# A change to a kernel

A Trainium2 kernel in raw Bass. Each change is traced through the code before it is run; then its result is given, and at the end why.

## The inputs

From the reference program:

~~~python
kernel_name = 'mk_xattn_ffn_d1_seqx_r8_02c0a2'
~~~

The reference program's inputs, by name, type and shape:

~~~text
x: float32 [4, 256, 128]
ctx_512: float32 [4, 64, 64]
L0_xattn_Wk: float32 [128, 128]
L0_xattn_bk: float32 [128]
L0_xattn_Wq: float32 [128, 128]
L0_xattn_bq: float32 [128]
L0_xattn_Wv: float32 [128, 128]
L0_xattn_bv: float32 [128]
L0_xattn_Wck: float32 [64, 128]
L0_xattn_bck: float32 [128]
L0_xattn_Wcq: float32 [128, 128]
L0_xattn_bcq: float32 [128]
L0_xattn_Wcv: float32 [64, 128]
L0_xattn_bcv: float32 [128]
L0_xattn_Wp: float32 [128, 128]
L0_xattn_bp: float32 [128]
L0_ffn_Wr: float32 [128, 32]
L0_ffn_br: float32 [32]
L0_ffn_Wg_s: float32 [128, 64]
L0_ffn_bg_s: float32 [64]
L0_ffn_Wu_s: float32 [128, 64]
L0_ffn_bu_s: float32 [64]
L0_ffn_Wd_s: float32 [64, 128]
L0_ffn_bd_s: float32 [128]
L0_ffn_Wg: float32 [32, 128, 64]
L0_ffn_bg: float32 [32, 64]
L0_ffn_Wu: float32 [32, 128, 64]
L0_ffn_bu: float32 [32, 64]
L0_ffn_Wd: float32 [32, 64, 128]
L0_ffn_bd: float32 [32, 128]
~~~

## The kernel

This version passes the check below. Parts that the changes do not touch are left out, as marked.

~~~python
from contextlib import ExitStack
import concourse.bass as bass
from concourse import mybir
F32 = mybir.dt.float32
F32R = mybir.dt.float32r
BF16 = mybir.dt.bfloat16
ACT = mybir.ActivationFunctionType
ALU = mybir.AluOpType
AX = mybir.AxisListType
P = 128
BATCH, SEQ, C = 4, 256, 128
CTX, CTX_C = 64, 64
HEADS, D = 16, 8
GROUP = 4
GROUPS = HEADS // GROUP
STEPS = BATCH * GROUPS
TOKENS = BATCH * SEQ
CTX_KEYS = BATCH * CTX
TILES = TOKENS // P
CHUNK = 512
CHUNKS = TOKENS // CHUNK
PARTS = 3
QUERY_PARTS, KEY_PARTS = (0, 1, 0), (0, 0, 1)
NORM_GROUPS = ((0, 2), (2, 4), (4, 8))
SHIFT_ROW = PARTS * GROUP * D
ROWS = SHIFT_ROW + GROUP
PART = GROUP * D
RING = 4
POOL_BLOCKS = 5
EXPERTS, TOP, INNER = 32, 8, 64
SPREADS = 4
SPREAD_UNITS = 4
PAIRS = EXPERTS // 2
UNITS = PAIRS + 1
SHARED = PAIRS
SCALE = float(1.0 / D ** 0.5)
LN_EPS = 1e-5
MASKED = -1e30
TINY = 1.37e-30
BIAS_GATE, BIAS_UP = 0, UNITS
BIAS_Q, BIAS_K, BIAS_CQ, BIAS_CK = range(2 * UNITS, 2 * UNITS + 4)
BIAS_ROWS = 2 * UNITS + 4
ORDER = ((1, BIAS_K), (0, BIAS_Q), (2, BIAS_CQ))
LEAD = 12
LAST = 4
WORK = ([(u, c) for c in range(CHUNKS) for u in range(LEAD)]
        + [(u, c) for u in range(LEAD, UNITS - LAST) for c in range(CHUNKS)]
        + [(u, c) for c in range(CHUNKS) for u in range(UNITS - LAST, UNITS)])
ITEMS = len(WORK)
assert WORK[-1][0] == SHARED
SLOTS = 6
ROUND_STEP = STEPS - SLOTS
FIRST_USE = {u: min(n for n, e in enumerate(WORK) if e[0] == u) for u in range(UNITS)}
ROUND_AT = {n: u for n, u in zip((2, 3, 4, 5, 6, 7, 14, 16, 18, 20, 22), range(SLOTS, UNITS))}
CHUNK_DONE = [max(n for n, e in enumerate(WORK) if e[1] == c) for c in range(CHUNKS)]
assert all(n < FIRST_USE[u] for n, u in ROUND_AT.items()) and len(ROUND_AT) == UNITS - SLOTS
B_NAT0, B_NATC, B_NAT1, B_ST, B_OUT, B_MISC = 0, 1, 2, 4, 6, 7
B_MAX = B_NAT1 + 1
B_GATE, B_UP, B_WIDE = 0, 2, 4
B_QKC, B_VALUE, B_BIAS, B_CK = 4, 7, 2, 3
B_CV = B_OUT
FIRST_BATCHES = 2
def build(nc, x, ctx, w, out):
    with ExitStack() as stack:
        def sb(name, shape, dt=F32, until=None):
            return (until or stack).enter_context(nc.sbuf_tensor(name, shape, dt))
        def sem(name):
            return stack.enter_context(nc.semaphore(name))
        psum = stack.enter_context(nc.psum_tensor("psum", [P, 8, CHUNK], F32))
# ... lines 70 to 88 left out
        w_r_lo = sb("w_r_lo", [P, EXPERTS], F32R)
        bias_rows = sb("bias_rows", [2 * UNITS, P])
        qkc_bias = sb("qkc_bias", [4, C])
        bias_cols = sb("bias_cols", [P, BIAS_ROWS])
# ... lines 93 to 131 left out
        with ExitStack() as attention:
# ... lines 133 to 140 left out
            spread_f = sb("spread_f", [P, SPREAD_UNITS, P], until=attention)
        w_late_hi = sb("w_late_hi", [P, UNITS - SLOTS, 3, P], F32R)
        w_late_lo = sb("w_late_lo", [P, UNITS - SLOTS, 3, P], F32R)
        gate = sb("gate", [P, 3, CHUNK])
        gated = sb("gated", [P, 3, CHUNK])
        hid = sb("hid", [P, 3, CHUNK])
        hid_hi = sb("hid_hi", [P, 3, CHUNK], F32R)
        hid_lo = sb("hid_lo", [P, 3, CHUNK], F32R)
        ffnT = sb("ffnT", [P, CHUNK])
        result = sb("result", [P, TILES, C])
# ... lines 151 to 187 left out
        ffn_lo = sem("ffn_lo")
        pool_lo_done = sem("pool_lo_done")
        v_chain = sem("v_chain")
        var_ready = sem("var_ready")
        x_normed = sem("x_normed")
        have_idents = sem("have_idents")
        w_qkv_split = sem("w_qkv_split")
        have_bias_cols = sem("have_bias_cols")
        have_ffn_bias = sem("have_ffn_bias")
        have_ctxT = sem("have_ctxT")
        ck_split = sem("ck_split")
        xT_split = sem("xT_split")
        qkc_split = sem("qkc_split")
        have_value = sem("have_value")
        have_cvalue = sem("have_cvalue")
        v_blocks_set = sem("v_blocks_set")
        a_blocks_set = sem("a_blocks_set")
        v_ckey_blocks_set = sem("v_ckey_blocks_set")
        a_ckey_blocks_set = sem("a_ckey_blocks_set")
        fill_set = sem("fill_set")
        have_neg_mean = sem("have_neg_mean")
        max_done = sem("max_done")
        normalized = sem("normalized")
        yT_split = sem("yT_split")
        x1_ready = sem("x1_ready")
        var2_ready = sem("var2_ready")
        x2_normed = sem("x2_normed")
        x2T_split = sem("x2T_split")
        w_r_split = sem("w_r_split")
        b_down_split = sem("b_down_split")
        logits_ready = sem("logits_ready")
        logits_guarded = sem("logits_guarded")
        weights_ready = sem("weights_ready")
        route_rounded = sem("route_rounded")
        route_ready = sem("route_ready")
        gated_done = sem("gated_done")
        hid_done = sem("hid_done")
        hid_lo_done = sem("hid_lo_done")
        last_hid = sem("last_hid")
        last_lo = sem("last_lo")
        result_ready = sem("result_ready")
        have_ctxT2 = sem("have_ctxT2")
        w_qkv_rounded = sem("w_qkv_rounded")
        ck_rounded = sem("ck_rounded")
        xT_rounded = sem("xT_rounded")
        qkc_rounded = sem("qkc_rounded")
        w_r_rounded = sem("w_r_rounded")
        b_down_rounded = sem("b_down_rounded")
        spread_copied = sem("spread_copied")
        ffn_rounded = sem("ffn_rounded")
        shift_placed = sem("shift_placed")
        exp_done = sem("exp_done")
        o_copied = sem("o_copied")
        yT_rounded = sem("yT_rounded")
        x2T_rounded = sem("x2T_rounded")
        exp_neg_ready = sem("exp_neg_ready")
        silu_ready = sem("silu_ready")
        routeT_ready = sem("routeT_ready")
        gate_done = sem("gate_done")
        hid_rounded = sem("hid_rounded")
        last_hi = sem("last_hi")
        ffnT_copied = sem("ffnT_copied")
        t_bias = sem("t_bias")
        t_ffn_bias = sem("t_ffn_bias")
        t_ctx = sem("t_ctx")
        m_ck = sem("m_ck")
        m_cv = sem("m_cv")
        t_x = sem("t_x")
        m_qkc = sem("m_qkc")
        m_v = sem("m_v")
        m_nat = sem("m_nat")
        t_max = sem("t_max")
        m_st = sem("m_st")
        m_out = sem("m_out")
        t_out = sem("t_out")
        t_y = sem("t_y")
        m_proj = sem("m_proj")
        t_x2 = sem("t_x2")
        m_router = sem("m_router")
# ... lines 267 to 269 left out
        m_wide = sem("m_wide")
        m_down = sem("m_down")
        t_ffn = sem("t_ffn")
        x_t = x.rearrange("a s c -> (a s) c").rearrange("(t p) c -> p t c", p=P)
        out_t = out.rearrange("a s c -> (a s) c").rearrange("(t p) c -> p t c", p=P)
        def row(v):
            return v.rearrange("(o n) -> o n", o=1)
        def bank(n, cols=CHUNK):
            return psum[:, n, 0:cols]
        def tokens(b, tile=None):
            lo = b * SEQ + (tile or 0) * P
            return slice(lo, lo + (SEQ if tile is None else P))
        TAIL = ("y_turn", "project", "x2_turn", "router")
# ... lines 283 to 288 left out
        for b in range(BATCH - 2):
            for n, name in enumerate(TAIL):
                tail_at.setdefault(4 * b + 6 + n, []).append((name, b))
            between_at[4 * b + 8] = [("norm", b)]
# ... lines 293 to 306 left out
        act_beside = {(0, "B"): [("x2_turn", 2)],
                      (2, "B"): [("router", 2)],
                      (2, "C"): [("y_turn", 3)],
                      (4, "B"): [("weights", 2)],
                      (5, "B"): [("norm", 3)],
                      (6, "B"): [("route_turn", 2)],
                      (6, "C"): [("x2_turn", 3)],
                      (8, "B"): [("router", 3)],
                      (9, "B"): [("weights", 3)],
                      (LEAD - 1, "B"): [("route_turn", 3)]}
        v_beside = {(0, "A"): [("turn_out", STEPS - 2)],
# ... lines 318 to 320 left out
                    (3, "C"): [("project", 3), ("stats", 3)],
                    (4, "A"): [("weights", 2)],
                    (5, "A"): [("weights_lo", 2)],
                    (7, "A"): [("x2_turn", 3)],
                    (7, "C"): [("router", 3)],
                    (8, "C"): [("top", 3), ("weights", 3)],
                    (9, "C"): [("weights_lo", 3)]}
        RSTD_ITEM = 4
        LAST_ITEM = ITEMS - 1
        POOL_LO = [*range(LEAD), LAST_ITEM - 2]
        VECTOR_LO = [n for n in range(LAST_ITEM) if n not in POOL_LO]
        def projected(b, n, half):
            if n == 0:
                return keys[:, half, tokens(b)]
            return queries[:, half, b, n - 1, :]
        def product_bank(b, n):
            if b < FIRST_BATCHES:
                return bank(B_QKC + n, SEQ)
            half = n % 2
            return psum[:, B_MISC, SEQ * half:SEQ * (half + 1)]
        def value_bank(b):
            half = b >= FIRST_BATCHES
            return psum[:, B_VALUE, SEQ * half:SEQ * (half + 1)]
        def turned_bank(i):
            return {STEPS - 4: B_NAT0, STEPS - 3: B_NATC, STEPS - 2: B_NAT1 + 1}.get(i, B_OUT)
        def hi_of(u):
            return w_ffn_hi[:, u, :, :] if u < SLOTS else w_late_hi[:, u - SLOTS, :, :]
        def lo_of(u):
            return w_ffn_lo[:, u, :, :] if u < SLOTS else w_late_lo[:, u - SLOTS, :, :]
        def lo_done(n):
            if n in POOL_LO:
                return pool_lo_done, POOL_LO.index(n) + 1
            return hid_lo_done, VECTOR_LO.index(n) + 1
        def routed(n):
            return sum(u != SHARED for u, _ in WORK[:n])
        def rows_of(n):
            return slice(INNER if WORK[n][0] == SHARED else 0, P)
        HALF = CHUNK // 2
        HALVES = (slice(0, HALF), slice(HALF, CHUNK))
        block = stack.enter_context(nc.Block())
        def rows_of_part(part):
            return slice(part, SHIFT_ROW, PARTS)
        def keys_of(b, g):
            if b == 0 and g:
                return pool_placed_k[g], 48
            return placed_k[b % 2][g], 48 * (b // 2 + (b % 2 == 1 or g == 0))
        def place_keys(eng, b, g, parts=range(PARTS)):
            mine = slice(PART * g, PART * (g + 1))
            for part in parts:
                half = KEY_PARTS[part]
                eng.dma_start(key_rows[rows_of_part(part), b % 2, g, :].bitcast(F32),
                              keys[mine, half, tokens(b)].bitcast(F32)).then_inc(keys_of(b, g)[0], 16)
        def place_queries(eng, b, g, parts=range(PARTS)):
            mine = slice(PART * g, PART * (g + 1))
            for part in parts:
                half = QUERY_PARTS[part]
                eng.dma_start(query_rows[rows_of_part(part), b % 2, g, :, :].bitcast(F32),
                              queries[mine, half, b, :, :].bitcast(F32)).then_inc(placed_q[b % 2][g], 16)
        def place_ctx_keys(eng, g):
            for part, half in enumerate(KEY_PARTS):
                eng.dma_start(ckey_rows[rows_of_part(part), g, :].bitcast(F32),
                              ckeys[PART * g:PART * (g + 1), half, :].bitcast(F32)).then_inc(placed_ck[g], 16)
        def key_block(i, j):
            b, g = divmod(i, GROUPS)
            return (key_blocks[0:ROWS, i % RING, j, :], key_rows[0:ROWS, b % 2, g, :].bitcast(F32),
                    head_mask[0:ROWS, j:j + 1])
        def first_blocks(i):
            if i < POOL_BLOCKS:
                return v_blocks_set, 2 * i + 2
            return pool_blocks_set, 2 * (i - POOL_BLOCKS) + 2
        def ckey_block(g, j):
            return (ckey_blocks[0:ROWS, g, :, j, :],
                    ckey_rows[0:ROWS, g, :].rearrange("p (b k) -> p b k", b=BATCH).bitcast(F32),
                    head_mask[0:ROWS, j:j + 1])
# ... lines 395 to 408 left out
        def load_unit(sp, u):
# ... lines 410 to 412 left out
            if u == SHARED:
                sp.dma_start(w_ffn[:, slot, 0, 0:INNER], w["Wg_s"]).then_inc(in_ffn[slot], 16)
                sp.dma_start(w_ffn[:, slot, 0, INNER:P], w["Wu_s"]).then_inc(in_ffn[slot], 16)
                sp.dma_start(w_ffn[INNER:P, slot, 2, :], w["Wd_s"]).then_inc(in_ffn[slot], 16)
                return
            for n, name in enumerate(("Wg", "Wu")):
# ... lines 419 to 423 left out
        def _(sp):
            def load_x(k):
                lo, hi = NORM_GROUPS[k]
                sp.dma_start(x_sb[:, lo:hi, :], x_t[:, lo:hi, :]).then_inc(in_x[k], 16)
            load_x(0)
            sp.dma_start(w_qkv[:, 1, :], w["Wk"]).then_inc(in_w_kq, 16)
            load_x(1)
            sp.dma_start(w_qkv[:, 0, :], w["Wq"]).then_inc(in_w_kq, 16)
            for name, r0 in (("bk", BIAS_K), ("bck", BIAS_CK)):
                sp.dma_start(qkc_bias[r0 - BIAS_Q:r0 - BIAS_Q + 1, :], row(w[name])).then_inc(in_k_bias, 16)
            sp.dma_start(w_qkv[:, 2, :], w["Wcq"]).then_inc(in_w_cqv, 16)
            sp.dma_start(w_qkv[:, 3, :], w["Wv"]).then_inc(in_w_cqv, 16)
            load_x(2)
            sp.dma_start(w_ctx[:, 1, :], w["Wcv"]).then_inc(in_w_cv, 16)
            for n, name in enumerate(("bv", "bcv")):
                sp.dma_start(b_wide[:, n, :], row(w[name]).to_broadcast([P, C])).then_inc(in_wide, 16)
            sp.wait_ge(bias_rows_set, 1)
            for name, r0 in (("bg", BIAS_GATE), ("bu", BIAS_UP)):
                sp.dma_start(bias_rows[r0:r0 + PAIRS, :],
                              w[name].rearrange("(p e) i -> p (e i)", e=2)).then_inc(in_small, 16)
            sp.dma_start(bias_rows[PAIRS:PAIRS + 1, 0:INNER], row(w["bg_s"])).then_inc(in_small, 16)
            sp.dma_start(bias_rows[BIAS_UP + PAIRS:BIAS_UP + UNITS, INNER:P], row(w["bu_s"])).then_inc(in_small, 16)
            sp.wait_ge(rows_set, 1)
            sp.wait_ge(qkc_rounded, 1)
            place_keys(sp, 0, 0, (0, 1))
            sp.wait_ge(qkc_split, 1)
            place_keys(sp, 0, 0, (2,))
            sp.wait_ge(qkc_split, 3)
            place_queries(sp, 0, 0, (1,))
            for g in range(1, GROUPS):
                place_queries(sp, 0, g)
            place_batch(sp, 1)
            sp.dma_start(w_qkv[:, 4, :], w["Wp"]).then_inc(in_w_p, 16)
            sp.dma_start(w_r[:, :], w["Wr"]).then_inc(in_router, 16)
            sp.wait_ge(b_down_set, 1)
            sp.dma_start(b_down[0:EXPERTS, :], w["bd"]).then_inc(in_down_bias, 16)
            sp.dma_start(b_down[EXPERTS:2 * EXPERTS, :], w["bd"]).then_inc(in_down_bias, 16)
            sp.dma_start(b_down[2 * EXPERTS:2 * EXPERTS + 1, :], row(w["bd_s"])).then_inc(in_down_bias, 16)
            sp.dma_start(b_wide[:, 2, :], row(w["bp"]).to_broadcast([P, C])).then_inc(in_bp, 16)
            sp.dma_start(b_r[:, :], row(w["br"]).to_broadcast([P, EXPERTS])).then_inc(in_router, 16)
            place_batch(sp, 2)
            for u in range(SLOTS // 2):
                load_unit(sp, u)
            place_batch(sp, 3)
            for u in range(SLOTS // 2, UNITS):
                load_unit(sp, u)
            for n, (first, end) in enumerate(((0, 4), (4, 6), (6, 8))):
                sp.wait_ge(result_ready, n + 1)
                sp.dma_start(out_t[:, first:end, :], result[:, first:end, :]).then_inc(stored, 16)
            sp.wait_ge(stored, 16 * 3)
        @block.gpsimd
        def _(pool):
            chained = [0]
            def chain(ins):
                chained[0] += 1
                ins.then_inc(g_chain, 1)
                pool.wait_ge(g_chain, chained[0])
# ... lines 481 to 489 left out
            def first_rstd(k):
                lo, hi = NORM_GROUPS[k]
                pool.wait_ge(var_ready, k + 1)
                pool.tensor_tensor(rstd[:, lo:hi], var_eps[:, lo:hi], minus_half[:, 0:hi - lo],
                                   ALU.pow).then_inc(have_rstd, 1)
# ... lines 495 to 520 left out
            def expand_ctx(g):
                pool.wait_ge(placed_ck[g], 48)
                for j in range(GROUP):
                    blocks, rows, mine = ckey_block(g, j)
                    pool.tensor_tensor(blocks, rows, mine.unsqueeze(2).to_broadcast([ROWS, BATCH, CTX]),
                                       ALU.mult).then_inc(pool_ckey_blocks_set, 1)
# ... lines 527 to 531 left out
            def add_bp(b):
                for t in (2 * b, 2 * b + 1):
                    ins = pool.tensor_tensor(x_sb[:, t, :], x_sb[:, t, :], b_wide[:, 2, :], ALU.add)
                ins.then_inc(have_x_bp, 1)
# ... lines 536 to 548 left out
            def split_unit(u):
                pool.wait_ge(ffn_rounded, u + 1)
                pool.tensor_tensor(lo_of(u), w_ffn[:, u % SLOTS, :, :], hi_of(u).bitcast(F32),
                                   ALU.subtract).then_inc(ffn_lo, 1)
            def add_y(i):
                b, g = divmod(i, GROUPS)
                pool.wait_ge(normalized, i + 1)
                if g == 0 and b >= 2:
                    pool.wait_ge(t_y, b - 1)
                pool.tensor_tensor(y_nat[:, b % 2, :, PART * g:PART * (g + 1)],
                                   o_norm[:, i % 2, 0:2 * PART].rearrange("p (t c) -> p t c", t=2),
                                   o_norm[:, i % 2, 2 * PART:4 * PART].rearrange("p (t c) -> p t c", t=2),
                                   ALU.add).then_inc(y_added, 1)
            def tail(name, b):
                if name == "project":
                    pool.wait_ge(var2_ready, b + 1)
                    pool.tensor_tensor(rstd[:, 2 * b:2 * b + 2], var_eps[:, 2 * b:2 * b + 2], minus_half[:, 0:2],
                                       ALU.pow).then_inc(have_rstd, 1)
                    pool.wait_ge(x2_normed, 2 * b + 2)
            def expand(i):
                pool.wait_ge(*keys_of(*divmod(i, GROUPS)))
                pool.wait_ge(m_st, 4 * (i - RING) + 4)
                for j in (0, 1):
                    blocks, rows, mine = key_block(i, j)
                    pool.tensor_tensor(blocks, rows, mine.to_broadcast([ROWS, SEQ]),
                                       ALU.mult).then_inc(pool_blocks_set, 1)
# ... lines 575 to 619 left out
            def lower_half(n):
                pool.wait_ge(hid_rounded, n + 1)
                if n >= 3:
                    pool.wait_ge(m_down, n - 2)
                pool.tensor_tensor(hid_lo[:, n % 3, :], hid[:, n % 3, :], hid_hi[:, n % 3, :].bitcast(F32),
                                   ALU.subtract).then_inc(pool_lo_done, 1)
            def last_norm():
                mine = slice(TILES - 2, TILES)
                pool.wait_ge(var2_ready, BATCH)
                chain(pool.tensor_tensor(rstd[:, mine], var_eps[:, mine], minus_half[:, 0:2], ALU.pow))
                chain(pool.tensor_tensor(minus_mean[:, :], moments[:, mine, 0], rstd[:, mine], ALU.mult))
                pool.tensor_tensor(neg_mean[:, mine], zeros[:, :], minus_mean[:, :], ALU.subtract).then_inc(have_rstd, 1)
# ... lines 632 to 644 left out
        def _(act):
# ... lines 646 to 649 left out
            def expand(i):
                b, g = divmod(i, GROUPS)
                if i == 0:
                    act.wait_ge(have_mask, 1)
                act.wait_ge(*keys_of(b, g))
                if i >= RING:
                    act.wait_ge(m_st, 4 * (i - RING) + 4)
                for j in (2, 3):
                    blocks, rows, mine = key_block(i, j)
                    act.activation(blocks, rows, ACT.Identity, scale=mine).then_inc(a_blocks_set, 1)
            def expand_ctx(g):
                act.wait_ge(placed_ck[g], 48)
                for j in (2, 3):
                    blocks, rows, mine = ckey_block(g, j)
                    act.activation(blocks, rows, ACT.Identity, scale=mine).then_inc(a_ckey_blocks_set, 1)
            def copy_hi(dst, src, done):
                act.copy(dst, src).then_inc(done, 1)
# ... lines 667 to 673 left out
            def round_x(b):
                act.wait_ge(t_x, b + 1)
                copy_hi(xT_hi[:, tokens(b)], bank(b % 2, SEQ), xT_rounded)
            def round_qkc(b, n):
                bias = ORDER[n][1]
                act.wait_ge(m_qkc, 3 * b + max(n, b >= FIRST_BATCHES) + 1)
                act.activation(projected(b, n, 0), product_bank(b, n), ACT.Identity,
                               bias=bias_cols[:, bias:bias + 1]).then_inc(qkc_rounded, 1)
# ... lines 682 to 701 left out
            def shift(i):
                b, g = divmod(i, GROUPS)
                act.wait_ge(t_max, i + 1)
                act.copy(query_rows[SHIFT_ROW:ROWS, b % 2, g, :, :],
                         psum[0:GROUP, B_MAX, :].rearrange("p (s n) -> p s n", s=2)).then_inc(shift_placed, 1)
            def exps(i, parts):
                if i >= 2:
                    act.wait_ge(m_out, i - 1)
                for c in parts:
                    act.wait_ge(m_st, 4 * i + c + 1)
                    act.activation(probs[:, i % 2, c, :], bank(B_ST + c % 2), ACT.Exp,
                                   scale=SCALE).then_inc(exp_done, 1)
            def copy_out(i):
                act.wait_ge(m_out, i + 1)
                if i >= 2:
                    act.wait_ge(t_out, i - 1)
                act.copy(o_sb[:, i % 2, :], bank(B_OUT)).then_inc(o_copied, 1)
            def round_unit(u):
                k = u % SLOTS
                act.wait_ge(in_ffn[k], 48 * (u // SLOTS + 1))
                act.copy(hi_of(u), w_ffn[:, k, :, :]).then_inc(ffn_rounded, 1)
            def tail(name, b):
                if name == "x_pair":
# ... lines 725 to 741 left out
            def tail_rest(name, b):
                if name == "router":
                    act.wait_ge(logits_ready, b + 1)
                    act.activation(exp_neg[:, :, :], logits[:, :, :], ACT.Exp, scale=-1.0).then_inc(exp_neg_ready, 1)
            def norm(t):
                act.activation(x1[:, t, :], x_sb[:, t, :], ACT.Identity, scale=rstd[:, t:t + 1],
                               bias=neg_mean[:, t:t + 1]).then_inc(x_normed, 1)
# ... lines 749 to 790 left out
            def left_over(n, slot):
                for name, b in act_beside.get((n, slot), ()):
                    if name == "router":
                        act.wait_ge(logits_ready, b + 1)
                        act.activation(logits[:, :, :], logits[:, :, :], ACT.Identity,
                                       bias=tiny[:, 0:1]).then_inc(logits_guarded, 1)
                        act.wait_ge(logits_guarded, b - 1)
                        act.activation(exp_neg[:, :, :], logits[:, :, :], ACT.Silu).then_inc(silu_ready, 1)
                    elif name == "weights":
                        act.wait_ge(weights_ready, b - 1)
                        act.wait_ge(t_route, b - 1)
                        for t in range(2):
                            act.activation(route[:, b % 2, t, 0:EXPERTS].bitcast(F32R), affinity[:, t, :],
                                           ACT.Identity, scale=r_top[:, t:t + 1]).then_inc(route_rounded, 1)
                    elif name == "norm":
                        act.wait_ge(have_rstd, len(NORM_GROUPS) + b + 1)
                        for t in range(2):
                            k = 2 * b + t
                            act.activation(x2_norm[:, t, :], x1[:, k, :], ACT.Identity, scale=rstd[:, k:k + 1],
                                           bias=neg_mean[:, k:k + 1]).then_inc(x2_normed, 1)
                    else:
                        tail(name, b)
# ... lines 813 to 825 left out
                tail(name, b)
            act.wait_ge(have_ffn_bias, 1)
            act.wait_ge(rows_landed, 1)
            act.activation(silu_table[:, 1:2], silu_table[:, 0:1], ACT.Silu)
            for n in range(ITEMS + 1):
                if n < ITEMS:
                    u, _ = WORK[n]
                    act.wait_ge(m_gate, n + 1)
                    if n >= 3:
                        if WORK[n - 3][0] == SHARED:
                            act.wait_ge(hid_done, n - 2)
                        else:
                            act.wait_ge(gated_done, routed(n - 2))
                    of = slice(0, INNER if u == SHARED else P)
                    for part in (slice(0, CHUNK),) if n < LAST_ITEM else HALVES:
                        act.activation(gate[rows_of(n), n % 3, part], psum[of, B_GATE + n % 2, part], ACT.Silu,
                                       bias=bias_cols[of, BIAS_GATE + u:BIAS_GATE + u + 1]).then_inc(gate_done, 1)
                if n == 0:
                    copy_out(STEPS - 1)
                left_over(n, "A")
                if 1 <= n <= LAST_ITEM:
                    act.wait_ge(hid_done, n)
                    if n >= 4:
                        act.wait_ge(m_down, n - 3)
                    act.copy(hid_hi[rows_of(n - 1), (n - 1) % 3, :],
                             hid[rows_of(n - 1), (n - 1) % 3, :]).then_inc(hid_rounded, 1)
                left_over(n, "B")
                left_over(n, "C")
                if n in ROUND_AT:
                    round_unit(ROUND_AT[n])
                if n == CHUNK_DONE[0] + 3:
                    act.wait_ge(m_down, CHUNK_DONE[0] + 1)
                    act.copy(ffnT[:, :], bank(6)).then_inc(ffnT_copied, 1)
            for h, part in enumerate(HALVES):
                act.wait_ge(last_hid, h + 1)
                if h == 0:
                    act.wait_ge(m_down, LAST_ITEM - 2)
                act.copy(hid_hi[INNER:P, LAST_ITEM % 3, part],
                         hid[INNER:P, LAST_ITEM % 3, part]).then_inc(last_hi, 1)
            act.wait_ge(m_down, ITEMS)
            act.wait_ge(t_ffn, 1)
            for part in HALVES:
                act.copy(ffnT[:, part], bank(7)[:, part]).then_inc(ffnT_copied, 1)
        @block.vector
        def _(dve):
            chained = [0]
            def chain(ins):
                chained[0] += 1
                ins.then_inc(v_chain, 1)
                dve.wait_ge(v_chain, chained[0])
            def norm_stats(src, tiles, done):
                for k in range(tiles.start, tiles.stop):
                    ins = dve.bn_stats(stats[:, k, :], src[:, k, :])
                chain(ins)
                for k in range(tiles.start, tiles.stop):
                    ins = dve.bn_aggr(moments[:, k, :], stats[:, k, :])
                chain(ins)
                dve.tensor_scalar(var_eps[:, tiles], moments[:, tiles, 1], LN_EPS, None, ALU.add).then_inc(done, 1)
            def lo_half(dst, src, hi, done):
                return dve.tensor_tensor(dst, src, hi.bitcast(F32), ALU.subtract).then_inc(done, 1)
            def stats_of(k):
                dve.wait_ge(in_x[k], 16)
                norm_stats(x_sb, slice(*NORM_GROUPS[k]), var_ready)
            def norm(k):
                dve.wait_ge(have_rstd, k + 1)
                for t in range(*NORM_GROUPS[k]):
                    dve.tensor_scalar(x1[:, t, :], x_sb[:, t, :], moments[:, t, 0:1], rstd[:, t:t + 1],
                                      ALU.subtract, ALU.mult).then_inc(x_normed, 1)
            def expand(i):
                b, g = divmod(i, GROUPS)
                dve.wait_ge(*keys_of(b, g))
                if i >= RING:
                    dve.wait_ge(m_st, 4 * (i - RING) + 4)
                for j in (0, 1):
                    blocks, rows, mine = key_block(i, j)
                    dve.tensor_scalar(blocks, rows, mine, None, ALU.mult).then_inc(v_blocks_set, 1)
            def expand_ctx(g):
                dve.wait_ge(placed_ck[g], 48)
                for j in (0, 1):
                    blocks, rows, mine = ckey_block(g, j)
                    dve.tensor_scalar(blocks, rows, mine, None, ALU.mult).then_inc(v_ckey_blocks_set, 1)
            def lo_weights(n):
                return dve.tensor_tensor(w_qkv_lo[:, n, :], w_qkv[:, n, :], w_qkv_hi[:, n, :].bitcast(F32),
                                         ALU.subtract)
# ... lines 910 to 919 left out
            def value_add(dst, src, which, done):
                dve.tensor_tensor(dst, src, which, ALU.add).then_inc(done, 1)
            def split_x(b):
                dve.wait_ge(xT_rounded, b + 1)
                lo_half(xT_lo[:, tokens(b)], bank(b % 2, SEQ), xT_hi[:, tokens(b)], xT_split)
            def split_qkc(b, n):
                bias = ORDER[n][1]
                dve.wait_ge(qkc_rounded, 3 * b + max(n, b >= FIRST_BATCHES) + 1)
                dve.scalar_tensor_tensor(out=projected(b, n, 1), in0=product_bank(b, n),
                                         scalar=bias_cols[:, bias:bias + 1],
                                         in1=projected(b, n, 0).bitcast(F32),
                                         op0=ALU.add, op1=ALU.subtract).then_inc(qkc_split, 1)
            def values(b):
                dve.wait_ge(m_v, b + 1)
                if b == 0:
                    dve.wait_ge(in_wide, 32)
                    dve.wait_ge(zeroed, 1)
                value_add(value[:, 2 * b:2 * b + 2, :, 0:D],
                          value_bank(b).rearrange("p (t h d) -> p t h d", t=2, h=HEADS),
                          b_wide[:, 0, :].rearrange("p (h d) -> p h d", h=HEADS).unsqueeze(1)
                          .to_broadcast([P, 2, HEADS, D]), have_value)
# ... lines 941 to 965 left out
            def cvalues():
                dve.wait_ge(m_cv, 1)
                dve.wait_ge(zeroed, 3)
                for h in range(2):
                    rows = slice(CTX * h, CTX * (h + 1))
                    src = psum[rows, B_CV, :].rearrange("p (b q e d) -> p b q e d", b=BATCH, e=2, d=D)[:, :, :, h, :]
                    wide = b_wide[rows, 1, :].rearrange("p (q e d) -> p q e d", e=2, d=D)[:, :, h, :]
                    value_add(cvalue[rows, :, :, 32 * h:32 * h + D], src,
                              wide.unsqueeze(1).to_broadcast([CTX, BATCH, HEADS // 2, D]), have_cvalue)
            def maxima(i, outputs=-1):
# ... lines 976 to 978 left out
                def tile_0():
                    dve.tensor_reduce(to[:, 0, :], bank(B_NAT0).rearrange("p (j k) -> p j k", j=GROUP),
                                      AX.X, ALU.max).then_inc(max_done, 1)
                def tile_1():
                    dve.tensor_reduce(to[:, 1, :],
                                      psum[:, B_NAT1:B_NAT1 + 2, :].rearrange("p k (j c) -> p j k c", j=GROUP),
                                      AX.XY, ALU.max).then_inc(max_done, 1)
                def context():
                    dve.tensor_reduce(to[:, 2:4, :],
                                      bank(B_NATC).rearrange("p (t j k) -> p t j k", t=2, j=GROUP),
                                      AX.X, ALU.max).then_inc(max_done, 1)
# ... lines 990 to 1006 left out
            def normalize(i):
                turned = bank(turned_bank(i)).rearrange("p (j d) -> p j d", d=32)
                dve.wait_ge(t_out, i + 1)
                chain(dve.reciprocal(r_den[:, :].unsqueeze(2), turned[:, :, D:D + 1]))
                if i >= 2:
                    dve.wait_ge(y_added, i - 1)
                dve.tensor_tensor(o_norm[:, i % 2, :].rearrange("p (j d) -> p j d", d=D), turned[:, :, 0:D],
                                  r_den[:, :].unsqueeze(2).to_broadcast([P, 16, D]), ALU.mult)\
                   .then_inc(normalized, 1)
# ... lines 1016 to 1043 left out
            def tail_rest(name, b):
                mine = slice(2 * b, 2 * b + 2)
                if name == "project":
                    dve.wait_ge(x1_ready, b + 1)
                    norm_stats(x1, mine, var2_ready)
                if name == "router" and b < 2:
                    dve.wait_ge(exp_neg_ready, b + 1)
                    chain(dve.tensor_scalar(exp_neg[:, :, :], exp_neg[:, :, :], 1.0, None, ALU.add))
                    chain(dve.reciprocal(affinity[:, :, :], exp_neg[:, :, :]))
                    best_of()
            def best_of():
                for t in range(2):
                    ins = dve.max(top[:, t, 0:TOP], affinity[:, t, :])
                chain(ins)
                for t in range(2):
                    dve.match_replace(not_top[:, t, :], top[:, t, 0:TOP], affinity[:, t, :], -1.0)
# ... lines 1060 to 1097 left out
            dve.tensor_copy(bias_cols[:, 0:2 * UNITS],
                            psum[:, B_BIAS, GROUP:GROUP + 2 * UNITS]).then_inc(have_ffn_bias, 1)
            dve.wait_ge(have_mask, 1)
            expand(0)
# ... lines 1102 to 1145 left out
            def residual(c, part, turned, done):
                first = (CHUNK * c + part.start) // P
                tiles = slice(first, first + (part.stop - part.start) // P)
                dve.wait_ge(t_ffn, done)
                dve.tensor_tensor(result[:, tiles, :], turned.rearrange("p (t h) -> p t h", h=C),
                                  x1[:, tiles, :], ALU.add).then_inc(result_ready, 1)
            def left_over(n, slot):
                for name, b in v_beside.get((n, slot), ()):
                    if name == "turn_out":
                        normalize(b)
                    elif name == "stats":
                        tail_rest("project", b)
                    elif name in ("top", "weights", "weights_lo", "norm"):
                        long_part(name, b)
                    else:
                        tail(name, b)
                        if name == "router":
                            tail_rest(name, b)
            def lower_half(n):
                dve.wait_ge(hid_rounded, n + 1)
                dve.wait_ge(m_down, n - 2)
                k, rows = n % 3, rows_of(n)
                lo_half(hid_lo[rows, k, :], hid[rows, k, :], hid_hi[rows, k, :], hid_lo_done)
            for n in range(ITEMS):
# ... lines 1170 to 1180 left out
                if n >= 3:
                    dve.wait_ge(hid_rounded, n - 2)
                    dve.wait_ge(*lo_done(n - 3))
                if u != SHARED:
# ... lines 1185 to 1188 left out
                else:
                    for h, part in enumerate((slice(0, CHUNK),) if n < LAST_ITEM else HALVES):
                        dve.wait_ge(gate_done, n + 1 + h)
                        dve.scalar_tensor_tensor(out=hid[INNER:P, n % 3, part],
                                                 in0=psum[INNER:P, B_GATE + n % 2, part],
                                                 scalar=bias_cols[INNER:P, BIAS_UP + u:BIAS_UP + u + 1],
                                                 in1=gate[INNER:P, n % 3, part], op0=ALU.add, op1=ALU.mult
                                                 ).then_inc(hid_done if n < LAST_ITEM else last_hid, 1)
                left_over(n, "C")
            lower_half(LAST_ITEM - 1)
            k = LAST_ITEM % 3
            for h, part in enumerate(HALVES):
                dve.wait_ge(last_hi, h + 1)
                if h == 0:
                    dve.wait_ge(m_down, LAST_ITEM - 2)
                lo_half(hid_lo[INNER:P, k, part], hid[INNER:P, k, part], hid_hi[INNER:P, k, part], last_lo)
            residual(0, slice(0, CHUNK), bank(6), 1)
            for h, part in enumerate(HALVES):
                residual(1, part, bank(h, HALF), 2 + h)
        def turn_ffn(pe, part, to, nth):
            pe.wait_ge(ffnT_copied, nth)
            for k in range((part.stop - part.start) // P):
                ins = pe.transpose(to[:, P * k:P * (k + 1)], ffnT[:, part.start + P * k:part.start + P * (k + 1)],
                                   ident[:, :])
            ins.then_inc(t_ffn, 1)
        @block.tensor
        def _(pe):
            misc_read = []
            def take_misc(reader, count):
                if misc_read:
                    pe.wait_ge(*misc_read.pop())
                if reader:
                    misc_read.append((reader, count))
            def product3(dst, w_hi, w_lo, x_hi, x_lo, start=True, stop=True):
                pe.matmul(dst, w_hi, x_hi, start=start, stop=False, skip_group_check=True)
                pe.matmul(dst, w_hi, x_lo, start=False, stop=False, skip_group_check=True)
                return pe.matmul(dst, w_lo, x_hi, start=False, stop=stop, skip_group_check=True)
            def turn_x(b):
                if b >= 2:
                    pe.wait_ge(xT_split, b - 1)
                for k in range(2):
                    pe.wait_ge(x_normed, 2 * b + k + 1)
                    ins = pe.transpose(psum[:, b % 2, P * k:P * (k + 1)], x1[:, 2 * b + k, :], ident[:, :])
                ins.then_inc(t_x, 1)
            def project(b):
                pe.wait_ge(xT_split, b + 1)
                pe.wait_ge(have_value, b)
                project_values(b)
                for n in range(3):
                    pe.wait_ge(qkc_split, 3 * (b - 1) + n + 1)
                    project_qkc(b, n)
            def project_qkc(b, n):
                tensor = ORDER[n][0]
                product3(product_bank(b, n), w_qkv_hi[:, tensor, :], w_qkv_lo[:, tensor, :],
                         xT_hi[:, tokens(b)], xT_lo[:, tokens(b)]).then_inc(m_qkc, 1)
            def project_values(b):
                for k in range(2):
                    t = tokens(b, k)
                    ins = product3(value_bank(b)[:, P * k:P * (k + 1)], xT_hi[:, t], xT_lo[:, t], w_qkv_hi[:, 3, :],
                                   w_qkv_lo[:, 3, :])
                ins.then_inc(m_v, 1)
            def run_idle(count, to):
                for _ in range(count):
                    pe.matmul(bank(to), fill[:, 0:P], fill[:, :], start=True, stop=True, skip_group_check=True)
# ... lines 1253 to 1272 left out
            pe.matmul(bank(B_CK, CTX_KEYS), w_ctx[:, 0, :], ctxT[:, :, 0, :], start=True,
                      stop=True).then_inc(m_ck, 1)
            pe.wait_ge(w_qkv_split, 2)
            project_qkc(0, 2)
# ... lines 1277 to 1280 left out
            pe.transpose(psum[:, B_BIAS, GROUP:GROUP + 2 * UNITS], bias_rows[:, :],
                         ident[0:2 * UNITS, 0:2 * UNITS]).then_inc(t_ffn_bias, 1)
            run_idle(5, B_NAT0)
            def context_values():
                pe.wait_ge(in_w_cv, 16)
                for b in range(BATCH):
                    ins = pe.matmul(psum[:, B_CV, C * b:C * (b + 1)], ctxT[:, b, :, :], w_ctx[:, 1, :], start=True,
                                    stop=True)
                ins.then_inc(m_cv, 1)
            def natural(i, output=-1):
                b, g = divmod(i, GROUPS)
                KR = SHIFT_ROW
# ... lines 1293 to 1302 left out
                def masked(to, q, k):
                    diagonal = q == k
                    if diagonal:
                        pe.matmul(to, ident_bf[:, :], causal[:, :, :], start=True, stop=False, skip_group_check=True)
                    return pe.matmul(to, query_rows[0:KR, b % 2, g, 0, P * q:P * (q + 1)],
                                     blocks[:, :, P * k:P * (k + 1)],
                                     start=not diagonal, stop=True, skip_group_check=True)
                def tile_1():
                    masked(bank(B_NAT1), 1, 0)
                    if i:
                        pe.wait_ge(shift_placed, i)
                    masked(bank(B_MAX), 1, 1).then_inc(m_nat, 1)
# ... lines 1315 to 1332 left out
            def turn_max(i):
# ... lines 1334 to 1341 left out
                for n in range(4):
                    ins = pe.matmul(psum[0:GROUP, B_MAX, P * n:P * (n + 1)], row_max[:, i % 2, n, :],
                                    ident_r[:, :], start=True, stop=True)
                ins.then_inc(t_max, 1)
            def scores(i, c):
# ... lines 1347 to 1352 left out
                if c < 2:
                    for j in range(2):
                        ins = pe.matmul(psum[:, to, SEQ * j:SEQ * (j + 1)],
                                        key_blocks[0:ROWS, i % RING, 2 * c + j, 0:P],
                                        query_rows[0:ROWS, b % 2, g, 0, :], start=True, stop=True)
                if c == 2:
                    for j in range(GROUP):
                        ins = pe.matmul(psum[:, to, P * j:P * (j + 1)], key_blocks[0:ROWS, i % RING, j, P:SEQ],
                                        query_rows[0:ROWS, b % 2, g, 0, P:SEQ], start=True, stop=True)
                if c == 3:
                    for j in range(2):
                        ins = pe.matmul(psum[:, to, SEQ * j:SEQ * (j + 1)],
                                        ckey_blocks[0:ROWS, g, b, 2 * j:2 * j + 2, :].rearrange("p j k -> p (j k)"),
                                        query_rows[0:ROWS, b % 2, g, 1, :], start=True, stop=True)
                ins.then_inc(m_st, 1)
            def attend_self(i):
# ... lines 1369 to 1377 left out
                for j in range(GROUP):
                    pe.matmul(psum[32 * j:32 * j + D + 1, B_OUT, 0:SEQ], value[:, 2 * b, GROUP * g + j, :],
                              probs[:, i % 2, j // 2, SEQ * (j % 2):SEQ * (j % 2 + 1)], start=True, stop=False,
                              skip_group_check=True)
                pe.wait_ge(selected, 2 * i + 2)
                for j in range(GROUP):
                    pe.matmul(psum[32 * j:32 * j + D + 1, B_OUT, P:SEQ], value[:, 2 * b + 1, GROUP * g + j, :],
                              probs[:, i % 2, 2, P * j:P * (j + 1)], start=False, stop=True, skip_group_check=True)
            def attend_context(i):
                b, g = divmod(i, GROUPS)
                pe.wait_ge(exp_done, 4 * i + 4)
                for j in range(2):
                    ins = pe.matmul(psum[64 * j:64 * j + 32 + D + 1, B_OUT, SEQ:2 * SEQ],
                                    cvalue[:, b, 2 * g + j, :], probs[:, i % 2, 3, SEQ * j:SEQ * (j + 1)],
                                    start=False, stop=True, skip_group_check=True)
                ins.then_inc(m_out, 1)
            def turn_out(i):
                pe.wait_ge(o_copied, i + 1)
                to = turned_bank(i)
                for n in range(4):
                    ins = pe.transpose(psum[:, to, P * n:P * (n + 1)], o_sb[:, i % 2, P * n:P * (n + 1)],
                                       ident[:, :])
                ins.then_inc(t_out, 1)
            def tail(name, b):
# ... lines 1402 to 1422 left out
                if name == "project":
                    pe.wait_ge(yT_split, b + 1)
                    pe.wait_ge(w_qkv_split, 3)
                    for t in range(2):
                        mine = slice(P * t, P * (t + 1))
                        ins = product3(psum[:, B_MISC, mine], yT_hi[:, mine], yT_lo[:, mine], w_qkv_hi[:, 4, :],
                                       w_qkv_lo[:, 4, :])
                    ins.then_inc(m_proj, 1)
# ... lines 1431 to 1435 left out
                if name == "router":
                    pe.wait_ge(x2T_split, b + 1)
                    pe.wait_ge(w_r_split, 1)
                    for t in range(2):
                        ins = product3(psum[:, B_MISC, EXPERTS * t:EXPERTS * (t + 1)], xT_hi[:, tokens(b, t)],
                                       xT_lo[:, tokens(b, t)], w_r_hi[:, :], w_r_lo[:, :])
                    ins.then_inc(m_router, 1)
# ... lines 1443 to 1476 left out
                    scores(i, 3)
                for name, b in tail_at.get(i, ()):
                    tail(name, b)
                if i and i + 2 < STEPS:
                    attend_self(i - 1)
                    attend_context(i - 1)
                for name, b in late_at.get(i, ()):
                    tail(name, b)
            def left_over(n, slot):
                for name, b in pe_beside.get((n, slot), ()):
                    if name == "attend":
                        attend_self(b)
                        attend_context(b)
                    elif name == "turn_out":
                        turn_out(b)
                    else:
                        tail(name, b)
            def project_gate(n):
                u, c = WORK[n]
                cols = slice(c * CHUNK, (c + 1) * CHUNK)
                if u == 0:
                    pe.wait_ge(x2T_split, 2 * c + 2)
                pe.wait_ge(ffn_lo, u + 1)
                if n < 2:
                    pe.wait_ge(normalized, STEPS - 3 + n)
                if n >= 2:
                    pe.wait_ge(gate_done, n - 1)
                    if WORK[n - 2][0] == SHARED:
                        pe.wait_ge(hid_done, n - 1)
                product3(bank(B_GATE + n % 2), hi_of(u)[:, 0, :], lo_of(u)[:, 0, :], xT_hi[:, cols],
                         xT_lo[:, cols]).then_inc(m_gate, 1)
            def spread_routes(n):
                u, c = WORK[n]
                if u == 0:
                    pe.wait_ge(routeT_ready, 2 * c + 2)
                if n >= 2:
                    pe.wait_ge(hid_done, n - 1)
                pe.matmul(bank(B_WIDE + n % 2), spread[:, u, :], routeT[:, c * CHUNK:(c + 1) * CHUNK], start=True,
                          stop=True).then_inc(m_wide, 1)
            pe.wait_ge(b_down_split, 1)
            for n in range(ITEMS + 2):
                if n < ITEMS:
                    u, c = WORK[n]
                    cols = slice(c * CHUNK, (c + 1) * CHUNK)
                    if n < LAST_ITEM:
                        project_gate(n)
                    left_over(n, "A")
                    if u != SHARED:
                        if n == 1:
                            pe.wait_ge(normalized, STEPS - 1)
                        if n >= 2:
                            pe.wait_ge(gated_done, routed(n - 1))
                        product3(bank(B_UP + n % 2), hi_of(u)[:, 1, :], lo_of(u)[:, 1, :], xT_hi[:, cols],
                                 xT_lo[:, cols]).then_inc(m_up, 1)
                    left_over(n, "B")
                    if u != SHARED and n != LEAD:
                        spread_routes(n)
                if n == LAST_ITEM - 1:
                    project_gate(LAST_ITEM)
                if n >= 2:
                    m = n - 2
                    u, c = WORK[m]
                    cols = slice(c * CHUNK, (c + 1) * CHUNK)
                    y = bank(6 + c)
                    rows = rows_of(m)
                    if u == 0:
                        if c:
                            take_misc(None, 0)
                        else:
                            pe.wait_ge(normalized, STEPS)
                        pe.matmul(y, b_down_hi[:, :], routeT[:, cols], start=True, stop=False, skip_group_check=True)
                        pe.matmul(y, b_down_lo[:, :], routeT[:, cols], start=False, stop=False, skip_group_check=True)
                    if m < LAST_ITEM:
                        pe.wait_ge(*lo_done(m))
                        product3(y, hi_of(u)[rows, 2, :], lo_of(u)[rows, 2, :], hid_hi[rows, m % 3, :],
                                 hid_lo[rows, m % 3, :], start=False, stop=u == UNITS - 1).then_inc(m_down, 1)
                    else:
                        for h, part in enumerate(HALVES):
                            pe.wait_ge(last_lo, h + 1)
                            ins = product3(y[:, part], hi_of(u)[rows, 2, :], lo_of(u)[rows, 2, :],
                                           hid_hi[rows, m % 3, part], hid_lo[rows, m % 3, part], start=False)
                        ins.then_inc(m_down, 1)
                if n == LEAD:
                    spread_routes(n)
                left_over(n, "C")
                if n == CHUNK_DONE[0] + 4:
                    turn_ffn(pe, slice(0, CHUNK), bank(6), 1)
            for h, part in enumerate(HALVES):
                turn_ffn(pe, part, bank(h), 2 + h)
NAMES = {
    "L0_xattn_": ("Wk", "bk", "Wq", "bq", "Wv", "bv", "Wck", "bck", "Wcq", "bcq", "Wcv", "bcv", "Wp", "bp"),
    "L0_ffn_": ("Wr", "br", "Wg_s", "bg_s", "Wu_s", "bu_s", "Wd_s", "bd_s", "Wg", "bg", "Wu", "bu", "Wd", "bd"),
}
def kernel(**inputs):
    import concourse.bacc as bacc
    import numpy as np
    from concourse.bass_utils import run_bass_kernel_spmd
    nc = bacc.Bacc("TRN2", target_bir_lowering=False, num_devices=1)
    arrays = {}
    def declare(name):
        a = np.ascontiguousarray(inputs[name])
        arrays[f"in_{name}"] = a
        return nc.dram_tensor(f"in_{name}", a.shape, mybir.dt.from_np(a.dtype), kind="ExternalInput").ap()
    x = declare("x")
    ctx = declare("ctx_512")
    w = {short: declare(prefix + short) for prefix, shorts in NAMES.items() for short in shorts}
    out = nc.dram_tensor("out_x", (BATCH, SEQ, C), F32, kind="ExternalOutput").ap()
    build(nc, x, ctx, w, out)
    r = run_bass_kernel_spmd(nc, [arrays], core_ids=[0])
    return r.results[0]["out_x"]
~~~

## The check

Each version is built for the chip and then run in the instruction-level simulator with its race detector on. The run must end, and the outputs must be finite and agree with the reference within bounds. A version can fail by a data race, a semaphore race, a deadlock, NaN or inf, wrong values, a read of memory that it has not written, or a refusal by the build. The simulator fills memory that was never written with NaN and refuses most reads of bytes that still belong to an earlier tile. The race detector takes semaphore waits and drains, with what follows from them, as order. Queue order serves between TensorE's matmuls and transposes, except in the row-tile case below; on another engine it does not order a compute instruction's write after an earlier compute instruction's read, whatever the distance. It also counts as data races, when nothing orders them, two engines on one PSUM bank and 32-partition quadrant, reads included; two matmuls from different row tiles of one tiling mode into one bank and quadrant; and two Pool instructions in which different Q7 cores both read or both write the same 16 partitions, the cores being counted from each operand's start partition. A wait on an engine's compute instruction covers its earlier compute instructions. Most reads of SBUF or PSUM bytes last written under another tensor's name are refused, padding included.

## Change 1, to the kernel above

~~~diff
--- before.py
+++ after.py
@@ -224,6 +224,7 @@
         hid_done = sem("hid_done")
         hid_lo_done = sem("hid_lo_done")
         last_hid = sem("last_hid")
+        m_down_part = sem("m_down_part")
         last_lo = sem("last_lo")
         result_ready = sem("result_ready")
         have_ctxT2 = sem("have_ctxT2")
@@ -862,9 +863,9 @@
                     act.wait_ge(m_down, LAST_ITEM - 2)
                 act.copy(hid_hi[INNER:P, LAST_ITEM % 3, part],
                          hid[INNER:P, LAST_ITEM % 3, part]).then_inc(last_hi, 1)
-            act.wait_ge(m_down, ITEMS)
             act.wait_ge(t_ffn, 1)
-            for part in HALVES:
+            for h, part in enumerate(HALVES):
+                act.wait_ge(m_down_part, h + 1)
                 act.copy(ffnT[:, part], bank(7)[:, part]).then_inc(ffnT_copied, 1)
         @block.vector
         def _(dve):
@@ -1513,6 +1514,8 @@
                     pe.wait_ge(hid_done, n - 1)
                 pe.matmul(bank(B_WIDE + n % 2), spread[:, u, :], routeT[:, c * CHUNK:(c + 1) * CHUNK], start=True,
                           stop=True).then_inc(m_wide, 1)
+            def down_part(y, weights, moving, stop=False):
+                return pe.matmul(y, weights, moving, start=False, stop=stop, skip_group_check=True)
             pe.wait_ge(b_down_split, 1)
             for n in range(ITEMS + 2):
                 if n < ITEMS:
@@ -1546,16 +1549,24 @@
                             pe.wait_ge(normalized, STEPS)
                         pe.matmul(y, b_down_hi[:, :], routeT[:, cols], start=True, stop=False, skip_group_check=True)
                         pe.matmul(y, b_down_lo[:, :], routeT[:, cols], start=False, stop=False, skip_group_check=True)
+                    down_hi, down_lo = hi_of(u)[rows, 2, :], lo_of(u)[rows, 2, :]
                     if m < LAST_ITEM:
+                        pe.wait_ge(hid_rounded, m + 1)
+                        down_part(y, down_hi, hid_hi[rows, m % 3, :])
+                        down_part(y, down_lo, hid_hi[rows, m % 3, :])
+                        if m == LAST_ITEM - 1:
+                            for h, part in enumerate(HALVES):
+                                last = hi_of(SHARED)[INNER:P, 2, :], lo_of(SHARED)[INNER:P, 2, :]
+                                pe.wait_ge(last_hi, h + 1)
+                                for weights in last:
+                                    down_part(y[:, part], weights, hid_hi[INNER:P, LAST_ITEM % 3, part])
                         pe.wait_ge(*lo_done(m))
-                        product3(y, hi_of(u)[rows, 2, :], lo_of(u)[rows, 2, :], hid_hi[rows, m % 3, :],
-                                 hid_lo[rows, m % 3, :], start=False, stop=u == UNITS - 1).then_inc(m_down, 1)
+                        down_part(y, down_hi, hid_lo[rows, m % 3, :],
+                                  stop=m == CHUNK_DONE[0]).then_inc(m_down, 1)
                     else:
                         for h, part in enumerate(HALVES):
                             pe.wait_ge(last_lo, h + 1)
-                            ins = product3(y[:, part], hi_of(u)[rows, 2, :], lo_of(u)[rows, 2, :],
-                                           hid_hi[rows, m % 3, part], hid_lo[rows, m % 3, part], start=False)
-                        ins.then_inc(m_down, 1)
+                            down_part(y[:, part], down_hi, hid_lo[rows, m % 3, part], stop=True).then_inc(m_down_part, 1)
                 if n == LEAD:
                     spread_routes(n)
                 left_over(n, "C")
~~~

### Trace

Step 1. The hunks in order.
- Names: a semaphore `m_down_part` is added.
- Scalar tail: `act.wait_ge(m_down, ITEMS)` goes. The two copies of `bank(7)[:, part]` into `ffnT` now each wait `m_down_part >= h + 1`.
- Tensor helper: `down_part` is one accumulating matmul with `start=False`.
- Tensor down projection: for m < LAST_ITEM, two matmuls on `hid_hi` follow `hid_rounded`, and the one on `hid_lo` follows `lo_done(m)` and raises `m_down`. At m == LAST_ITEM - 1 the `hid_hi` products of the last item go in between. The last item keeps only two `hid_lo` products, one per half, each raising `m_down_part`.

Step 2. The numbers. `WORK` has 12 items of chunk 0 (0-11), 12 of chunk 1 (12-23), unit 12 for both chunks (24, 25), units 13-16 of chunk 0 (26-29) and units 13-16 of chunk 1 (30-33). So ITEMS = 34, LAST_ITEM = 33, CHUNK_DONE = [29, 33]. Items 29 and 33 are SHARED and use rows 64-127. Chunk 1 accumulates in bank 7, chunk 0 in bank 6.

Step 3. Does each product survive the split? `product3` gave hi·hi, hi·lo, lo·hi. Item m now gets down_hi·hid_hi, down_lo·hid_hi, down_hi·hid_lo: the same three terms in another order. Item 33 gets `for weights in last` on `hid_hi` for both halves while m = 32, then `down_hi` on `hid_lo` at m = 33, where u = 16 and rows are 64-127. `last` takes the same rows of the same unit. The bias matmul with `start=True` comes at m = 12 for bank 7, ahead of all of them, and every added matmul has `start=False`, so no `has_written` bits are cleared. Only rounding order differs.

Step 4. Is `hid_hi` ready at the earlier reads? For m = 0, `hid_rounded >= 1` is met by the copy at Scalar trip n = 1, which writes slot 0. For m = 13 the value is 14, raised at trip 14. For m = 32 it is 33, raised at trip 33, since `1 <= n <= LAST_ITEM` gives 33 increments. For item 33, `last_hi >= h + 1` follows the copy into slot 33 % 3 = 0, half by half. Weights of unit 16 were waited for by `pe.wait_ge(ffn_lo, u + 1)` in `project_gate(29)`, and the low part is made from the high part. These reads are covered.

Step 5. Is a slot overwritten while the early matmuls still read it? The Scalar copy of item n - 1 waits `m_down >= n - 3`, which is raised by the last matmul of item n - 4, the previous owner of that slot. The early matmuls stand before that one on the queue, and the wait covers them. Item 33 writes slot 0 after `m_down >= 31`, that is after item 30. Nothing writes slot 0 of `hid_hi` later.

Step 6. Can the new waits close a cycle? At trip n = 34 the Tensor engine waits `hid_rounded >= 33`, then `last_hi >= 1` and `>= 2`. Scalar raises `last_hi` after `last_hid` and `m_down >= 31`; item 30's `m_down` was raised at trip 32. `last_hid` needs the gate halves, hence `project_gate(33)`, issued at trip 32. The `hid_lo` of item 32 needs `hid_rounded >= 33` and `m_down >= 30`. None of these waits for item 32's own `m_down`. `m_down` now ends at 33 instead of 34; the printed waits reach 31 at most once the ITEMS wait is gone. Vector's line `dve.wait_ge(m_down, LAST_ITEM - 2)` is 31 as well. Part of Vector's per-item loop is left out, so its placement of `lower_half` is not judged. No cycle shows.

Step 7. Do row tiles matter? Item 32 uses 128 rows and item 33 uses 64, in one bank. The order becomes 128, 64, 128, 64. The stated race concerns different row tiles of one tiling mode; here a 128-row array and one 64-row tile alternate, and the 64-row products all use the same tile, rows 64-127. Items 28 and 29 already run 128 then 64 in bank 6 with no semaphore between those two writes. That closes for the rule as given.

Step 8. What does Scalar's tail now overlap with? Previously `act.wait_ge(m_down, ITEMS)` put both reads of bank 7 after the last matmul of both halves. Now, for h = 0, Scalar waits `m_down_part >= 1`, raised by the matmul on columns 0-255, and reads `bank(7)[:, 0:256]` on all 128 partitions. Tensor meanwhile goes on to `pe.wait_ge(last_lo, 2)` and writes `y[:, 256:512]`, also bank 7 on all 128 partitions. The columns are disjoint, but the Trainium skill's PSUM page states that two engines on one bank and quadrant collide whatever the address, and that the guard must be by bank and quadrant.

Step 9. Does any other chain order those two? For the read to come after the second write, Scalar would need a wait that the second matmul meets: `t_ffn >= 1` comes from `turn_ffn` of chunk 0 at trip 33, earlier, and `m_down_part >= 2` stands after the first copy in Scalar's loop. For the second write to come after the read, Tensor's `last_lo >= 2` would have to follow the copy; it follows Vector's subtraction, which follows `last_hi >= 2`, raised before Scalar enters the tail. `ffnT_copied` is waited on by Tensor only in the later `turn_ffn(pe, part, bank(h), 2 + h)`. Neither direction is ordered.

Step 10. Is the rest of the tail sound? `turn_ffn` for half 0 writes bank 0 after `ffnT_copied >= 2`, as before, and the second copy reads bank 7 after both products. `ffnT` is rewritten after `t_ffn >= 1`. The only printed hole is the one in steps 8 and 9.

Step 11. Weighing. The arithmetic, slot reuse and waits hold, and no build rule is visibly broken. The first copy of bank 7 and the second-half matmul into bank 7 are unordered on every schedule, on all four quadrants, so the race detector should report a PSUM bank conflict. The forecast is a data race.

Verdict before the run: it fails with a data race (chance of passing: 4 in 100).

### Result

The version failed with a data race.

~~~text
PsumBankConflict: PSUM bank conflict (core 0): Activation READ(psum) and the earlier PE WRITE(psum) both use PSUM bank 7, partitions 0-31, and nothing orders them: the earlier instruction is PE instruction #1085 and engine Activation is only synchronized with PE instructions through #1084.
Prior Instruction I-3792 :  PE Matmult wait:S[last_lo]>=2 out=[dt.float32@psum_set+3840:[[4096, 128], [1, 256]]] in=[dt.float32r@hid_lo_set+98560:[[1536, 64], [1, 256]], dt.float32r@w_late_hi_set+274432:[[4224, 64], [1, 128]]] start_tensor_calc=False stop_tensor_calc=True tile_size=(64, 128) tile_position=(64, 0)  update:S[m_down_part]++1
Current Instruction I-1323 : ACT TensorCopy wait:S[m_down_part]>=1 out=[dt.float32@ffnT_set:[[512, 128], [1, 256]]] in=[dt.float32@psum_set+3584:[[4096, 128], [1, 256]]]  update:S[ffnT_copied]++1
~~~

## Trying a fix

Steps 8 and 9 found it: `I-1323` reads bank 7 from 3584 (7 * 512) after `m_down_part >= 1`, PE instruction #1084; `I-3792`, #1085, writes columns 256-511 from 3840. The first copy must wait for both halves' products, `m_down_part >= 2`.

~~~diff
--- before.py
+++ after.py
@@ -865,6 +865,6 @@
                          hid[INNER:P, LAST_ITEM % 3, part]).then_inc(last_hi, 1)
             act.wait_ge(t_ffn, 1)
-            for h, part in enumerate(HALVES):
-                act.wait_ge(m_down_part, h + 1)
+            act.wait_ge(m_down_part, len(HALVES))
+            for part in HALVES:
                 act.copy(ffnT[:, part], bank(7)[:, part]).then_inc(ffnT_copied, 1)
         @block.vector
~~~

Both reads of bank 7 now follow its last write, whichever half they take. The Tensor engine reaches count 2 through `last_lo >= 2`, which rests on `last_hi >= 2`, raised before this wait, so no cycle appears. The early `hid_hi` products stay. The remaining risk is a fault in the reordered 128-row and 64-row products, or in left-out lines, that the first report hid; the slot and count arithmetic speaks against it. Chance of passing: 93 in 100.

The patched version passed the check.

The pass bears out that waiting for both half products before either copy closes the conflict; the patched version was not run on a chip. It is a cure, since neither read of bank 7 can meet a write there any longer. It gives up the overlap of the first copy with the second half's product, so the count 1 of `m_down_part` serves no wait. The early `hid_hi` products stay.

## Why change 1 failed

The deciding rule stands in the check and on the Trainium skill's PSUM page: two engines are kept apart by bank and quadrant, not by address, reads included. Before the change, `act.wait_ge(m_down, ITEMS)` protected both copies, since `m_down` reached 34 only with the matmul of the last half.

A chip would be harmed too if the accesses overlap in time: the page reports `PSUM_COLLISION`, with colliding reads mostly wrong, even at disjoint columns. The failing version was not run on a chip.

The trace in hindsight. The forecast was right, and by the real cause; steps 8 and 9 decide the case, and their conclusion holds. One detail of step 9 is false: the Tensor engine does not wait on `ffnT_copied` only in the later `turn_ffn` calls. The `turn_ffn` at trip 33 waits `ffnT_copied >= 1`, which the copy of bank 6 meets, so that wait does not order the two accesses to bank 7.

Another false detail stands in step 7: "with no semaphore between those two writes". In the original kernel `pe.wait_ge(*lo_done(m))` for m = 29 stands between the products of items 28 and 29. Item 29's `lower_half` itself waits `hid_rounded >= 30` and, of `m_down`, only `>= 27`, that is item 26. Whether waits that stand before it on Vector's queue order the two writes depends on lines that are left out.

The patched version keeps the early `hid_hi` products and passes in the simulator. Step 6 left Vector's placement of `lower_half` open because lines are left out; the pass shows no deadlock there. For step 7, no race was reported over the alternation of 128-row and 64-row products in bank 7.

To carry over. When one completion wait is split into a wait per column half of a PSUM bank, check whether the producer still writes the other half in the same bank and quadrants while the reader runs; disjoint columns do not separate two engines.
